# A change to a kernel

A Trainium2 kernel in Tile. Each change is traced through the code before it is run; then its result is given, and at the end why.

## The inputs

From the reference program:

~~~python
kernel_name = 'mk_adaln_d1_jaxref_r8_f4a0f6'
~~~

The reference program's inputs, by name, type and shape:

~~~text
L0_attn_x: float32 [2, 1024, 256]
L0_attn_Wq: float32 [256, 2048]
L0_attn_bq: float32 [2048]
L0_attn_Wk: float32 [256, 2048]
L0_attn_bk: float32 [2048]
L0_attn_Wv: float32 [256, 2048]
L0_attn_bv: float32 [2048]
L0_attn_Wo: float32 [2048, 256]
L0_attn_bo: float32 [256]
L0_ffn_wq_gate: int32 [704, 256]
L0_ffn_s_gate: float32 [704]
L0_ffn_wq_up: int32 [704, 256]
L0_ffn_s_up: float32 [704]
L0_ffn_wq_down: int32 [256, 704]
L0_ffn_s_down: float32 [256]
L0_c: float32 [2, 256]
L0_wmod: float32 [256, 1536]
~~~

## The kernel

This version passes the check below.

~~~python
from contextlib import ExitStack
import numpy as np
import concourse.bass as bass
import concourse.tile as tile
from concourse import mybir
from concourse.bass import ts
from concourse.masks import make_identity
from concourse._compat import with_exitstack
F32 = mybir.dt.float32
I32 = mybir.dt.int32
AF = mybir.ActivationFunctionType
ALU = mybir.AluOpType
PSUM = bass.MemoryType.PSUM
P = 128
B, S, D = 2, 1024, 256
H, DH = 16, 128
HID = 704
NT = S // P
KC = D // P
HG = 2
NG = H // HG
NF = (HID + P - 1) // P
QB = 512
NB = S // QB
EPS = 1e-5
ZERO_POINT = 128.0
SCALE = DH ** -0.5
MASKED = -1e37
FLT_MAX = float(np.finfo(np.float32).max)
@with_exitstack
def adaln_block(ctx: ExitStack, tc: tile.TileContext, a, cos_d, sin_d, out):
    nc = tc.nc
    pool = lambda name, bufs, **k: ctx.enter_context(tc.tile_pool(name=name, bufs=bufs, **k))
    const = pool("const", 1)
    small = pool("small", 6)
    xnp = pool("xn", 5)
    fpool = pool("f", 2)
    ps_tr = pool("ps_tr", 2, space=PSUM)
    ps_mm = pool("ps_mm", 2, space=PSUM)
    ps_sc = pool("ps_sc", 2, space=PSUM)
    x = [const.tile([P, NT, D], F32, name=f"x{b}") for b in range(B)]
    x_d = a["L0_attn_x"]
    rows = const.tile([66, P], F32, name="rows")
    nc.gpsimd.memset(rows, 0.0)
    R_BQ, R_BK, R_BV, R_C, R_SD, R_SG, R_SU = 0, 16, 32, 48, 52, 54, 60
    def load_x(b, eng):
        for q in range(4):
            eng.dma_start(
                x[b][:, 2 * q : 2 * q + 2, :],
                x_d[b, 2 * q * P : (2 * q + 2) * P, :].rearrange("(t p) d -> p t d", p=P),
            )
    load_x(0, nc.sync)
    for r, name in ((R_BQ, "L0_attn_bq"), (R_BK, "L0_attn_bk"), (R_BV, "L0_attn_bv")):
        nc.scalar.dma_start(rows[r : r + H, :], a[name].rearrange("(h p) -> h p", p=P))
    nc.scalar.dma_start(rows[R_C : R_C + 4, :], a["L0_c"].rearrange("b (k p) -> (b k) p", p=P))
    nc.scalar.dma_start(rows[R_SD : R_SD + 2, :], a["L0_ffn_s_down"].rearrange("(k p) -> k p", p=P))
    full = (HID // P) * P
    for r, name in ((R_SG, "L0_ffn_s_gate"), (R_SU, "L0_ffn_s_up")):
        nc.scalar.dma_start(rows[r : r + NF - 1, :], a[name][:full].rearrange("(k p) -> k p", p=P))
        nc.scalar.dma_start(
            rows[r + NF - 1 : r + NF, : HID - full],
            a[name][full:].rearrange("(k p) -> k p", k=1),
        )
    ident = const.tile([P, P], F32, name="ident")
    make_identity(nc, ident)
    mask = const.tile([P, NT, P], F32, name="mask")
    nc.gpsimd.memset(mask, 0.0)
    nc.gpsimd.affine_select(
        out=mask[:, NT - 1, :],
        in_=mask[:, NT - 1, :],
        compare_op=ALU.is_ge,
        fill=MASKED,
        base=0,
        pattern=[[-1, P]],
        channel_multiplier=1,
    )
    eps_t = const.tile([P, 1], F32, name="eps_t")
    nc.gpsimd.memset(eps_t, EPS)
    ones = const.tile([P, P], F32, name="ones")
    nc.gpsimd.memset(ones, 1.0)
    cols = const.tile([P, 66], F32, name="cols")
    modT = const.tile([P, 4, KC, B], F32, name="modT")
    gate = {
        (n, b): const.tile([P, D], F32, name=f"g{n}{b}") for n in ("a", "b") for b in range(B)
    }
    bo_bc = const.tile([P, D], F32, name="bo_bc")
    nc.scalar.dma_start(bo_bc, a["L0_attn_bo"].rearrange("(o d) -> o d", o=1).to_broadcast([P, D]))
    bvacc = const.tile([P, D], F32, name="bvacc")
    nc.gpsimd.memset(bvacc, 0.0)
    wmod = fpool.tile([P, KC, 6 * D], F32, tag="f", name="wmod")
    for k in range(KC):
        nc.scalar.dma_start(wmod[:, k, :], a["L0_wmod"][k * P : (k + 1) * P, :])
    pt = ps_tr.tile([P, 512], F32, tag="tr", name="pt_cols")
    nc.tensor.transpose(pt[:, :66], rows, ident[:66, :66])
    nc.vector.tensor_copy(cols, pt[:, :66])
    sc = const.tile([P, B, KC], F32, name="sc")
    nc.scalar.activation(sc.rearrange("p b k -> p (b k)"), cols[:, R_C : R_C + 4], AF.Silu)
    sc_bc = fpool.tile([P, B, KC, P], F32, tag="f", name="sc_bc")
    for b in range(B):
        for k in range(KC):
            nc.vector.tensor_scalar(sc_bc[:, b, k, :], ones, sc[:, b, k : k + 1], None, ALU.mult)
    pm = ps_mm.tile([P, 512], F32, tag="mm", name="pm")
    for n, m in enumerate((0, 1, 3, 4)):
        for f in range(KC):
            at = (n * KC + f) * B
            for k in range(KC):
                nc.tensor.matmul(
                    pm[:, at : at + B],
                    wmod[:, k, m * D + f * P : m * D + (f + 1) * P],
                    sc[:, :, k],
                    start=(k == 0),
                    stop=(k == KC - 1),
                )
    nc.vector.tensor_copy(modT.rearrange("p n f b -> p (n f b)"), pm[:, : 4 * KC * B])
    for n in (1, 3):
        nc.vector.tensor_scalar(modT[:, n], modT[:, n], 1.0, None, ALU.add)
    for n, m in (("a", 2), ("b", 5)):
        for b in range(B):
            pg = ps_mm.tile([P, 512], F32, tag="mm", name=f"pg_{n}{b}")
            for k in range(KC):
                nc.tensor.matmul(
                    pg[:, :D],
                    sc_bc[:, b, k, :],
                    wmod[:, k, m * D : (m + 1) * D],
                    start=(k == 0),
                    stop=(k == KC - 1),
                )
            sgn = xnp.tile([P, D], F32, tag="xn", name=f"sgn_{n}{b}")
            nc.vector.tensor_scalar(sgn, pg[:, :D], 0.0, 2.0, ALU.is_ge, ALU.mult)
            mag = xnp.tile([P, D], F32, tag="xn", name=f"mag_{n}{b}")
            nc.vector.tensor_scalar(mag, pg[:, :D], -1.0, None, ALU.mult)
            nc.vector.scalar_tensor_tensor(mag, pg[:, :D], 0.25, mag, ALU.max, ALU.max)
            nc.vector.scalar_tensor_tensor(gate[n, b], sgn, -1.0, mag, ALU.add, ALU.mult)
    hpool = pool("hT", 1)
    wpool = pool("w", 2)
    vpool = pool("v", 2)
    qkpool = pool("qk", 2)
    rot = pool("rot", 2)
    ppool = pool("p", 4)
    ptpool = pool("pT", 1)
    opool = pool("attnT", 2)
    h2pool = pool("h2", 1)
    spool = pool("s", 2)
    ypool = pool("y", 2)
    cos_t = hpool.tile([P, S], F32, name="cos_t")
    sin_t = hpool.tile([P, S], F32, name="sin_t")
    stats = {}
    def ln_stats(b, name):
        mv = small.tile([P, NT, 2], F32, tag="mv", name=f"mv_{name}{b}", bufs=2)
        for t in range(NT):
            st = small.tile([P, 6], F32, tag="st", name=f"st_{name}{b}_{t}")
            nc.vector.bn_stats(st, x[b][:, t, :])
            nc.vector.bn_aggr(mv[:, t, :], st)
        rstd = small.tile([P, NT], F32, tag="rstd", name=f"rstd_{name}{b}", bufs=2)
        nc.scalar.activation(rstd, mv[:, :, 1], AF.Sqrt, bias=eps_t)
        nc.vector.reciprocal(rstd, rstd)
        stats[b, name] = mv, rstd
    xns = {}
    def ln_scale(b, name, blk):
        mv, rstd = stats[b, name]
        for t in range(4 * blk, 4 * blk + 4):
            xn = xnp.tile([P, D], F32, tag="xn", name=f"xn_{name}{b}_{t}")
            nc.vector.tensor_scalar(
                xn, x[b][:, t, :], mv[:, t, 0:1], rstd[:, t : t + 1], ALU.subtract, ALU.mult
            )
            xns[b, name, t] = xn
    def ln_turn(b, name, blk, which, dest):
        for f in range(KC):
            pt = ps_tr.tile([P, 512], F32, tag="tr", name=f"ptx_{name}{b}_{blk}_{f}")
            for j in range(4):
                nc.tensor.transpose(
                    pt[:, ts(j, P)], xns[b, name, 4 * blk + j][:, ts(f, P)], ident
                )
            nc.vector.tensor_scalar(
                dest[:, f, :],
                pt,
                modT[:, which + 1, f, b : b + 1],
                modT[:, which, f, b : b + 1],
                ALU.mult,
                ALU.add,
            )
    wT = {n: const.tile([P, KC, HID], F32, name=f"w{n}T") for n in ("gate", "up")}
    wdT = [const.tile([P, NF, D], F32, name=f"wdT{b}") for b in range(B)]
    deqs = {}
    def ffn_weight_load(n, r_s):
        raw = fpool.tile([P, NF, D], I32, tag="f", name=f"raw_{n}")
        src = a[f"L0_ffn_wq_{n}"]
        nc.scalar.dma_start(raw[:, : NF - 1, :], src[:full].rearrange("(c p) d -> p c d", p=P))
        nc.scalar.dma_start(raw[: HID - full, NF - 1, :], src[full:])
        deq = fpool.tile([P, NF, D], F32, tag="f", name=f"deq_{n}")
        for c in range(NF):
            m = min(P, HID - c * P)
            nc.gpsimd.tensor_scalar(
                deq[:m, c, :],
                raw[:m, c, :],
                -ZERO_POINT,
                cols[:m, r_s + c : r_s + c + 1],
                ALU.add,
                ALU.mult,
            )
        deqs[n] = deq
    def ffn_weight_turn(n, k):
        for c0, c1 in ((0, 4), (4, NF)):
            pt = ps_tr.tile([P, 512], F32, tag="tr", name=f"ptw_{n}{k}{c0}")
            for c in range(c0, c1):
                m = min(P, HID - c * P)
                nc.tensor.transpose(
                    pt[:, (c - c0) * P : (c - c0) * P + m], deqs[n][:m, c, ts(k, P)], ident[:m, :m]
                )
            w = min(c1 * P, HID) - c0 * P
            nc.scalar.copy(wT[n][:, k, c0 * P : c0 * P + w], pt[:, :w])
    def ffn_down_load():
        raw = fpool.tile([P, KC, HID], I32, tag="f", name="raw_down")
        nc.scalar.dma_start(raw, a["L0_ffn_wq_down"].rearrange("(k p) h -> p k h", p=P))
        deq = fpool.tile([P, KC, NF * P], F32, tag="f", name="deq_down")
        nc.gpsimd.memset(deq[:, :, HID:], 0.0)
        for k in range(KC):
            nc.gpsimd.tensor_scalar(
                deq[:, k, :HID],
                raw[:, k, :],
                -ZERO_POINT,
                cols[:, R_SD + k : R_SD + k + 1],
                ALU.add,
                ALU.mult,
            )
        deqs["down"] = deq
    def ffn_down_turn(c0):
        pt = ps_tr.tile([P, 512], F32, tag="tr", name=f"ptw_down{c0}")
        for c in range(c0, c0 + 2):
            for k in range(KC):
                nc.tensor.transpose(
                    pt[:, (c - c0) * D + k * P : (c - c0) * D + (k + 1) * P],
                    deqs["down"][:, k, ts(c, P)],
                    ident,
                )
        for b in range(B):
            nc.vector.tensor_tensor(
                wdT[b][:, c0 : c0 + 2, :],
                pt.rearrange("p (c d) -> p c d", c=2),
                gate["b", b].unsqueeze(1).to_broadcast([P, 2, D]),
                ALU.mult,
            )
    hT = {}
    def load_proj(b, g):
        w = {}
        for n in ("q", "k", "v"):
            t = wpool.tile([P, KC, HG * DH], F32, tag=f"w{n}", name=f"w{n}_{b}{g}")
            nc.sync.dma_start(
                t, a[f"L0_attn_W{n}"][:, ts(g, HG * DH)].rearrange("(k p) n -> p k n", p=P)
            )
            w[n] = t
        weights[b, g] = w
    def load_out(b, g):
        t = wpool.tile([P, HG, D], F32, tag="wo", name=f"wo_{b}{g}")
        nc.sync.dma_start(
            t, a["L0_attn_Wo"][ts(g, HG * DH), :].rearrange("(h p) d -> p h d", p=P)
        )
        if b == 0:
            for h in range(HG):
                c = R_BV + g * HG + h
                bw = small.tile([P, D], F32, tag="bw", name=f"bw_{g}{h}", bufs=2)
                nc.gpsimd.tensor_scalar(bw, t[:, h, :], cols[:, c : c + 1], None, ALU.mult)
                nc.gpsimd.tensor_tensor(bvacc, bvacc, bw, ALU.add)
        for h in range(HG):
            nc.gpsimd.tensor_tensor(t[:, h, :], t[:, h, :], gate["a", b], ALU.mult)
        weights[b, g]["o"] = t
    gbo = {}
    def bias_row():
        pb = ps_mm.tile([P, 512], F32, tag="mm", name="pbias")
        nc.tensor.matmul(pb[:, :D], ones, bvacc, start=True, stop=True)
        nc.vector.tensor_tensor(bo_bc, pb[:, :D], bo_bc, ALU.add)
        for b in range(B):
            gbo[b] = const.tile([P, D], F32, name=f"gbo{b}")
            nc.gpsimd.tensor_tensor(gbo[b], gate["a", b], bo_bc, ALU.mult)
    def add_bias(b, t):
        nc.gpsimd.tensor_tensor(x[b][:, t, :], x[b][:, t, :], gbo[b], ALU.add)
    vs, qks, outs, dens, rdens, probs, pTs = {}, {}, {}, {}, {}, {}, {}
    weights = {}
    def project_v(b, g, t):
        if t == 0:
            vs[b, g] = vpool.tile([P, NT, HG * DH], F32, tag="v", name=f"v_{b}{g}")
        pv = ps_mm.tile([P, 512], F32, tag="mm", name=f"pv_{b}{g}{t}")
        for j in range(2):
            n, r = divmod(t + j, QB // P)
            for k in range(KC):
                nc.tensor.matmul(
                    pv[:, ts(j, HG * DH)],
                    hT[b, n][:, k, ts(r, P)],
                    weights[b, g]["v"][:, k, :],
                    start=(k == 0),
                    stop=(k == KC - 1),
                )
        nc.scalar.copy(vs[b, g][:, t : t + 2, :].rearrange("p t d -> p (t d)"), pv)
    def project_qk(u, s, n):
        b, g, h = u
        head = g * HG + h
        if n == 0:
            qks[u, s] = qkpool.tile([P, S], F32, tag=f"{s}T", name=f"{s}T_{b}{g}{h}")
        dst = qks[u, s]
        pq = ps_mm.tile([P, 512], F32, tag="mm", name=f"p{s}_{b}{g}{h}{n}")
        for k in range(KC):
            nc.tensor.matmul(
                pq,
                weights[b, g][s][:, k, ts(h, DH)],
                hT[b, n][:, k, :],
                start=(k == 0),
                stop=(k == KC - 1),
            )
        c = (R_BQ if s == "q" else R_BK) + head
        sl, half = ts(n, QB), DH // 2
        r1 = rot.tile([P, QB], F32, tag="r1", name=f"r1_{s}{b}{g}{h}{n}")
        for to, of in ((slice(0, half), slice(half, DH)), (slice(half, DH), slice(0, half))):
            nc.vector.scalar_tensor_tensor(
                r1[to], pq[of], cols[of, c : c + 1], sin_t[of, sl], ALU.add, ALU.mult
            )
        nc.vector.scalar_tensor_tensor(
            dst[:, sl], pq, cols[:, c : c + 1], cos_t[:, sl], ALU.add, ALU.mult
        )
        nc.gpsimd.tensor_tensor(dst[:, sl], dst[:, sl], r1, ALU.add)
    def score(u, i):
        b, g, h = u
        tag = f"{b}{g}{h}{i}"
        qT, kT = qks[u, "q"], qks[u, "k"]
        L = (i + 1) * P
        if i == 0:
            dens[u] = small.tile([P, NT], F32, tag="den", name=f"den_{tag}", bufs=2)
            rdens[u] = small.tile([P, NT], F32, tag="rden", name=f"rden_{tag}", bufs=2)
        ps = ps_sc.tile([P, S], F32, tag="sc", name=f"ps_{tag}")
        for c in range(0, L, 512):
            e = min(L, c + 512)
            nc.tensor.matmul(ps[:, c:e], qT[:, ts(i, P)], kT[:, c:e], start=True, stop=True)
        nmax = small.tile([P, 1], F32, tag="nmax", name=f"nmax_{tag}")
        nc.vector.tensor_tensor_reduce(
            ps[:, :L],
            ps[:, :L],
            mask[:, NT - 1 - i :, :].rearrange("p t k -> p (t k)"),
            -SCALE,
            FLT_MAX,
            ALU.add,
            ALU.min,
            nmax,
        )
        return ps, nmax
    def expo(u, i, ps, nmax):
        b, g, h = u
        tag = f"{b}{g}{h}{i}"
        L = (i + 1) * P
        p = ppool.tile([P, S], F32, tag="p", name=f"p_{tag}")
        nc.scalar.activation(
            p[:, :L], ps[:, :L], AF.Exp, bias=nmax, scale=-1.0, accum_out=dens[u][:, i : i + 1]
        )
        probs[u, i] = p
    def turned(u, i):
        b, g, h = u
        tag = f"{b}{g}{h}{i}"
        blk = i // 4
        if i % 4 == 0:
            pTs[u, blk] = ptpool.tile([P, 4 * (blk + 1), QB], F32, tag=f"pT{blk}", name=f"pT_{tag}")
        p = probs.pop((u, i))
        for c in range(0, i + 1, 4):
            e = min(i + 1, c + 4)
            pt = ps_tr.tile([P, 512], F32, tag="tr", name=f"pt_{tag}_{c}")
            for k in range(c, e):
                nc.tensor.transpose(pt[:, ts(k - c, P)], p[:, ts(k, P)], ident)
            nc.scalar.copy(
                pTs[u, blk][:, c:e, ts(i % 4, P)],
                pt[:, : (e - c) * P].rearrange("p (c q) -> p c q", q=P),
            )
    def values(u, blk):
        b, g, h = u
        if blk == 0:
            outs[u] = opool.tile([P, S], F32, tag="o", name=f"o_{b}{g}{h}")
        po = ps_mm.tile([P, 512], F32, tag="mm", name=f"po_{b}{g}{h}{blk}")
        last = 4 * blk + 3
        for k in range(last + 1):
            off = max(0, k - 4 * blk) * P
            nc.tensor.matmul(
                po[:, off:],
                vs[b, g][:, k, ts(h, DH)],
                pTs[u, blk][:, k, off:],
                start=(k == 0),
                stop=(k == last),
            )
        nc.scalar.copy(outs[u][:, ts(blk, QB)], po)
    def project_out(u, t):
        b, g, h = u
        if t == 0:
            nc.vector.reciprocal(rdens[u], dens[u])
        py = ps_mm.tile([P, 512], F32, tag="mm", name=f"py_{b}{g}{h}{t}")
        nc.tensor.matmul(
            py[:, :D], outs[u][:, ts(t, P)], weights[b, g]["o"][:, h, :], start=True, stop=True
        )
        nc.vector.scalar_tensor_tensor(
            x[b][:, t, :], py[:, :D], rdens[u][:, t : t + 1], x[b][:, t, :], ALU.mult, ALU.add
        )
    h2s, gTs = {}, {}
    def new_h2(b, blk):
        where, tag = (hpool, f"hT{blk}") if b else (h2pool, f"h2{blk}")
        h2s[b, blk] = where.tile([P, KC, QB], F32, tag=tag, name=f"h2_{b}{blk}")
        return h2s[b, blk]
    def hidden(b, blk, c):
        if c == 0:
            gTs[b, blk] = fpool.tile([P, NF, QB], F32, tag="f", name=f"gT_{b}{blk}")
        m = min(P, HID - c * P)
        pg = ps_sc.tile([P, S], F32, tag="sc", name=f"pgu_{b}{blk}{c}")
        for j, n in enumerate(("gate", "up")):
            for k in range(KC):
                nc.tensor.matmul(
                    pg[:m, ts(j, QB)],
                    wT[n][:, k, c * P : c * P + m],
                    h2s[b, blk][:, k, :],
                    start=(k == 0),
                    stop=(k == KC - 1),
                )
        sg = spool.tile([P, QB], F32, tag="sg", name=f"sg_{b}{blk}{c}")
        nc.scalar.activation(sg[:m], pg[:m, :QB], AF.Silu)
        nc.vector.tensor_tensor(gTs[b, blk][:m, c, :], sg[:m], pg[:m, QB:], ALU.mult)
    def down(b, blk, j):
        t = blk * 4 + j
        pd = ps_mm.tile([P, 512], F32, tag="mm", name=f"pd_{b}{t}")
        for c in range(NF):
            m = min(P, HID - c * P)
            nc.tensor.matmul(
                pd[:, :D],
                gTs[b, blk][:m, c, ts(j, P)],
                wdT[b][:m, c, :],
                start=(c == 0),
                stop=(c == NF - 1),
            )
        yo = ypool.tile([P, D], F32, tag="yo", name=f"yo_{b}{t}")
        nc.vector.tensor_tensor(yo, pd[:, :D], x[b][:, t, :], ALU.add)
        nc.sync.dma_start(out[b, ts(t, P), :], yo)
    units = [(b, g, h) for b in range(B) for g in range(NG) for h in range(HG)]
    N = len(units)
    def extras(n, i):
        if n == 3 and i == 2:
            ffn_weight_load("gate", R_SG)
        if n == 4 and i in (1, 5):
            ffn_weight_turn("gate", i // 4)
        if n == 5 and i == 2:
            ffn_weight_load("up", R_SU)
        if n == 6 and i in (1, 5):
            ffn_weight_turn("up", i // 4)
        if n == 7 and i == 2:
            ffn_down_load()
        if n == 8 and i in (1, 3, 5):
            ffn_down_turn(i - 1)
        if n == 13 and i == 6:
            ln_stats(1, "a")
        if n == 14 and i in (4, 6):
            ln_scale(1, "a", i // 2 - 2)
        if n == 14 and i in (5, 7):
            blk = i // 2 - 2
            hT[1, blk] = hpool.tile([P, KC, QB], F32, tag=f"hT{blk}", name=f"hT1_{blk}")
            ln_turn(1, "a", blk, 0, hT[1, blk])
        if n == 14 and i == 2:
            bias_row()
        if n == 15:
            add_bias(0, i)
        if n == 20:
            add_bias(1, i)
        if n == 17 and i == 0:
            ln_stats(0, "b")
        if n == 17 and i in (2, 4):
            ln_scale(0, "b", i // 2 - 1)
        if n == 17 and i in (3, 5):
            blk = i // 2 - 1
            ln_turn(0, "b", blk, 2, new_h2(0, blk))
    with tc.manual_schedule():
        load_proj(0, 0)
        nc.scalar.dma_start(cos_t, cos_d)
        nc.scalar.dma_start(sin_t, sin_d)
        load_out(0, 0)
        load_x(1, nc.sync)
        ln_stats(0, "a")
        for blk in range(NB):
            hT[0, blk] = hpool.tile([P, KC, QB], F32, tag=f"hT{blk}", name=f"hT0_{blk}")
            ln_scale(0, "a", blk)
            ln_turn(0, "a", blk, 0, hT[0, blk])
            for s in ("q", "k"):
                project_qk(units[0], s, blk)
        for t in range(0, NT, 2):
            project_v(0, 0, t)
        for n, u in enumerate(units):
            b, g, h = u
            prev = units[n - 1] if n else None
            nxt = units[n + 1] if n + 1 < N else None
            nb, ng = (b, g + 1) if g + 1 < NG else (b + 1, 0)
            more = nb < B
            if h == 0 and more:
                load_proj(nb, ng)
            for i in range(NT):
                ps, nmax = score(u, i)
                if i >= 2:
                    turned(u, i - 2)
                elif prev:
                    turned(prev, i + 6)
                expo(u, i, ps, nmax)
                extras(n, i)
                if i == 0 and nxt:
                    project_qk(nxt, "q", 0)
                    project_qk(nxt, "k", 0)
                if i == 1 and nxt:
                    project_qk(nxt, "q", 1)
                if i == 2 and prev:
                    values(prev, 1)
                if i == 3 and nxt:
                    project_qk(nxt, "k", 1)
                if i in (3, 4, 5) and prev:
                    for t in ((0, 1), (2, 3, 4), (5, 6, 7))[i - 3]:
                        project_out(prev, t)
                if i == 6:
                    values(u, 0)
                if i == 6 and h == 0 and more:
                    load_out(nb, ng)
                if i in (5, 7) and more:
                    project_v(nb, ng, 4 * h + i - 5)
        u = units[-1]
        turned(u, 6)
        hidden(0, 0, 0)
        turned(u, 7)
        hidden(0, 0, 1)
        values(u, 1)
        hidden(0, 0, 2)
        hidden(0, 0, 3)
        for t in range(NT):
            project_out(u, t)
        hidden(0, 0, 4)
        ln_stats(1, "b")
        ln_scale(1, "b", 0)
        hidden(0, 0, 5)
        for c in range(NF):
            hidden(0, 1, c)
            if c in (1, 2, 3, 4):
                down(0, 0, c - 1)
        ln_turn(1, "b", 0, 2, new_h2(1, 0))
        ln_scale(1, "b", 1)
        for c in range(NF):
            hidden(1, 0, c)
            if c in (1, 2, 3, 4):
                down(0, 1, c - 1)
        ln_turn(1, "b", 1, 2, new_h2(1, 1))
        for c in range(NF):
            hidden(1, 1, c)
            if c in (1, 2, 3, 4):
                down(1, 0, c - 1)
        for j in range(4):
            down(1, 1, j)
_INS = [
    "L0_attn_x", "L0_attn_Wq", "L0_attn_bq", "L0_attn_Wk", "L0_attn_bk", "L0_attn_Wv",
    "L0_attn_bv", "L0_attn_Wo", "L0_attn_bo", "L0_ffn_wq_gate", "L0_ffn_s_gate",
    "L0_ffn_wq_up", "L0_ffn_s_up", "L0_ffn_wq_down", "L0_ffn_s_down", "L0_c", "L0_wmod",
]
def _rotary_tables():
    f = np.float32
    inv = f(1.0) / f(10000.0) ** (np.arange(0, DH, 2, dtype=f) / f(DH))
    pos = np.outer(np.arange(S, dtype=f), inv).T
    cos, sin = np.cos(pos), np.sin(pos)
    return (
        np.ascontiguousarray(np.concatenate([cos, cos]).astype(f)),
        np.ascontiguousarray(np.concatenate([sin, -sin]).astype(f)),
    )
def kernel(**inputs):
    import concourse.bacc as bacc
    from concourse.bass_utils import run_bass_kernel_spmd
    nc = bacc.Bacc(
        "TRN2", target_bir_lowering=False, num_devices=1, dynamic_dma_scratch_size=4096
    )
    arrays, args = {}, {}
    def given(name, v):
        v = np.ascontiguousarray(v)
        arrays[name] = v
        return nc.dram_tensor(name, v.shape, mybir.dt.from_np(v.dtype), kind="ExternalInput").ap()
    for name in _INS:
        args[name] = given(f"in_{name}", inputs[name])
    cos, sin = _rotary_tables()
    cos_d, sin_d = given("rotary_cos", cos), given("rotary_sin", sin)
    out = nc.dram_tensor("out_0", (B, S, D), F32, kind="ExternalOutput").ap()
    with tile.TileContext(nc) as tc:
        adaln_block(tc, args, cos_d, sin_d, out)
    r = run_bass_kernel_spmd(nc, [arrays], core_ids=[0])
    return r.results[0]["out_0"]
~~~

## The check

Each version is built for the chip and then run in the instruction-level simulator with its race detector on. The run must end, and the outputs must be finite and agree with the reference within bounds. A version can fail by a data race, a semaphore race, a deadlock, NaN or inf, wrong values, a read of memory that it has not written, or a refusal by the build. The simulator fills memory that was never written with NaN and refuses most reads of bytes that still belong to an earlier tile. Tile gives a tile its slot at its first write; tiles of one tag take their slots in the order in which the code first writes them, while other ready work may be reordered; a deadlock over slots is found when the kernel is built. The race detector takes semaphore waits and drains, with what follows from them, as order. Queue order serves between TensorE's matmuls and transposes, except in the row-tile case below; on another engine it does not order a compute instruction's write after an earlier compute instruction's read, whatever the distance. It also counts as data races, when nothing orders them, two engines on one PSUM bank and 32-partition quadrant, reads included; two matmuls from different row tiles of one tiling mode into one bank and quadrant; and two Pool instructions in which different Q7 cores both read or both write the same 16 partitions, the cores being counted from each operand's start partition. A wait on an engine's compute instruction covers its earlier compute instructions. Most reads of SBUF or PSUM bytes last written under another tensor's name are refused, padding included.

## Change 1, to the kernel above

~~~diff
--- before.py
+++ after.py
@@ -33,10 +33,9 @@
     pool = lambda name, bufs, **k: ctx.enter_context(tc.tile_pool(name=name, bufs=bufs, **k))
     const = pool("const", 1)
     small = pool("small", 6)
-    xnp = pool("xn", 5)
+    xnp = pool("xn", 4)
     fpool = pool("f", 2)
-    ps_tr = pool("ps_tr", 2, space=PSUM)
-    ps_mm = pool("ps_mm", 2, space=PSUM)
+    ps_mm = pool("ps_mm", 4, space=PSUM)
     ps_sc = pool("ps_sc", 2, space=PSUM)
     x = [const.tile([P, NT, D], F32, name=f"x{b}") for b in range(B)]
     x_d = a["L0_attn_x"]
@@ -90,7 +89,7 @@
     wmod = fpool.tile([P, KC, 6 * D], F32, tag="f", name="wmod")
     for k in range(KC):
         nc.scalar.dma_start(wmod[:, k, :], a["L0_wmod"][k * P : (k + 1) * P, :])
-    pt = ps_tr.tile([P, 512], F32, tag="tr", name="pt_cols")
+    pt = ps_mm.tile([P, 512], F32, tag="mm", name="pt_cols")
     nc.tensor.transpose(pt[:, :66], rows, ident[:66, :66])
     nc.vector.tensor_copy(cols, pt[:, :66])
     sc = const.tile([P, B, KC], F32, name="sc")
@@ -136,12 +135,10 @@
     vpool = pool("v", 2)
     qkpool = pool("qk", 2)
     rot = pool("rot", 2)
-    ppool = pool("p", 4)
+    ppool = pool("p", 3)
     ptpool = pool("pT", 1)
     opool = pool("attnT", 2)
     h2pool = pool("h2", 1)
-    spool = pool("s", 2)
-    ypool = pool("y", 2)
     cos_t = hpool.tile([P, S], F32, name="cos_t")
     sin_t = hpool.tile([P, S], F32, name="sin_t")
     stats = {}
@@ -166,7 +163,7 @@
             xns[b, name, t] = xn
     def ln_turn(b, name, blk, which, dest):
         for f in range(KC):
-            pt = ps_tr.tile([P, 512], F32, tag="tr", name=f"ptx_{name}{b}_{blk}_{f}")
+            pt = ps_mm.tile([P, 512], F32, tag="mm", name=f"ptx_{name}{b}_{blk}_{f}")
             for j in range(4):
                 nc.tensor.transpose(
                     pt[:, ts(j, P)], xns[b, name, 4 * blk + j][:, ts(f, P)], ident
@@ -201,7 +198,7 @@
         deqs[n] = deq
     def ffn_weight_turn(n, k):
         for c0, c1 in ((0, 4), (4, NF)):
-            pt = ps_tr.tile([P, 512], F32, tag="tr", name=f"ptw_{n}{k}{c0}")
+            pt = ps_mm.tile([P, 512], F32, tag="mm", name=f"ptw_{n}{k}{c0}")
             for c in range(c0, c1):
                 m = min(P, HID - c * P)
                 nc.tensor.transpose(
@@ -225,7 +222,7 @@
             )
         deqs["down"] = deq
     def ffn_down_turn(c0):
-        pt = ps_tr.tile([P, 512], F32, tag="tr", name=f"ptw_down{c0}")
+        pt = ps_mm.tile([P, 512], F32, tag="mm", name=f"ptw_down{c0}")
         for c in range(c0, c0 + 2):
             for k in range(KC):
                 nc.tensor.transpose(
@@ -350,42 +347,59 @@
             p[:, :L], ps[:, :L], AF.Exp, bias=nmax, scale=-1.0, accum_out=dens[u][:, i : i + 1]
         )
         probs[u, i] = p
+    t32 = [const.tile([P, 4 * 2 * NT * 32], F32, name=f"t32_{j}") for j in range(2)]
+    for t in t32:
+        nc.gpsimd.memset(t, 0.0)
+    turns = [0]
     def turned(u, i):
         b, g, h = u
-        tag = f"{b}{g}{h}{i}"
         blk = i // 4
+        KT = 4 * (blk + 1)
+        J = 4 if blk == 0 else 2
+        t = t32[turns[0] % 2].rearrange("p (c j k b) -> p c j k b", c=4, j=J, k=KT)
+        p = probs.pop((u, i))
+        nc.vector.transpose(
+            t[:, :, i % J, : i + 1, :].rearrange("p c k b -> p k c b"),
+            p[:, : (i + 1) * P].rearrange("p (k c a) -> p k c a", c=4, a=32),
+        )
         if i % 4 == 0:
-            pTs[u, blk] = ptpool.tile([P, 4 * (blk + 1), QB], F32, tag=f"pT{blk}", name=f"pT_{tag}")
-        p = probs.pop((u, i))
-        for c in range(0, i + 1, 4):
-            e = min(i + 1, c + 4)
-            pt = ps_tr.tile([P, 512], F32, tag="tr", name=f"pt_{tag}_{c}")
-            for k in range(c, e):
-                nc.tensor.transpose(pt[:, ts(k - c, P)], p[:, ts(k, P)], ident)
-            nc.scalar.copy(
-                pTs[u, blk][:, c:e, ts(i % 4, P)],
-                pt[:, : (e - c) * P].rearrange("p (c q) -> p c q", q=P),
-            )
-    def values(u, blk):
+            pTs[u, blk] = ptpool.tile(
+                [P, 4, 4, KT, 32], F32, tag=f"pT{blk}", name=f"pT_{b}{g}{h}{blk}"
+            )
+        if i % J < J - 1:
+            return
+        at = i % 4 + 1 - J
+        for c in range(4):
+            for r in range(4):
+                nc.sync.dma_start(
+                    pTs[u, blk][32 * c : 32 * c + 32, r, at : at + J], t[32 * r : 32 * r + 32, c]
+                )
+        turns[0] += 1
+    pos = {}
+    def values(u, blk, k0, k1):
         b, g, h = u
-        if blk == 0:
+        if blk == 0 and k0 == 0:
             outs[u] = opool.tile([P, S], F32, tag="o", name=f"o_{b}{g}{h}")
-        po = ps_mm.tile([P, 512], F32, tag="mm", name=f"po_{b}{g}{h}{blk}")
+        if k0 == 0:
+            pos[u, blk] = ps_mm.tile([P, 512], F32, tag="mm", name=f"po_{b}{g}{h}{blk}")
+        po = pos[u, blk]
         last = 4 * blk + 3
-        for k in range(last + 1):
-            off = max(0, k - 4 * blk) * P
+        pT = pTs[u, blk].rearrange("p r i k b -> p i r k b")
+        for k in range(k0, k1):
+            off = max(0, k - 4 * blk)
             nc.tensor.matmul(
-                po[:, off:],
+                po[:, off * P :],
                 vs[b, g][:, k, ts(h, DH)],
-                pTs[u, blk][:, k, off:],
+                pT[:, off:, :, k, :],
                 start=(k == 0),
                 stop=(k == last),
             )
-        nc.scalar.copy(outs[u][:, ts(blk, QB)], po)
+        if k1 == last + 1:
+            nc.scalar.copy(outs[u][:, ts(blk, QB)], po)
     def project_out(u, t):
         b, g, h = u
-        if t == 0:
-            nc.vector.reciprocal(rdens[u], dens[u])
+        if t % 4 == 0:
+            nc.vector.reciprocal(rdens[u][:, t : t + 4], dens[u][:, t : t + 4])
         py = ps_mm.tile([P, 512], F32, tag="mm", name=f"py_{b}{g}{h}{t}")
         nc.tensor.matmul(
             py[:, :D], outs[u][:, ts(t, P)], weights[b, g]["o"][:, h, :], start=True, stop=True
@@ -412,7 +426,7 @@
                     start=(k == 0),
                     stop=(k == KC - 1),
                 )
-        sg = spool.tile([P, QB], F32, tag="sg", name=f"sg_{b}{blk}{c}")
+        sg = ppool.tile([P, QB], F32, tag="p", name=f"sg_{b}{blk}{c}")
         nc.scalar.activation(sg[:m], pg[:m, :QB], AF.Silu)
         nc.vector.tensor_tensor(gTs[b, blk][:m, c, :], sg[:m], pg[:m, QB:], ALU.mult)
     def down(b, blk, j):
@@ -427,7 +441,7 @@
                 start=(c == 0),
                 stop=(c == NF - 1),
             )
-        yo = ypool.tile([P, D], F32, tag="yo", name=f"yo_{b}{t}")
+        yo = rot.tile([P, D], F32, tag="r1", name=f"yo_{b}{t}")
         nc.vector.tensor_tensor(yo, pd[:, :D], x[b][:, t, :], ALU.add)
         nc.sync.dma_start(out[b, ts(t, P), :], yo)
     units = [(b, g, h) for b in range(B) for g in range(NG) for h in range(HG)]
@@ -447,8 +461,8 @@
             ffn_down_turn(i - 1)
         if n == 13 and i == 6:
             ln_stats(1, "a")
-        if n == 14 and i in (4, 6):
-            ln_scale(1, "a", i // 2 - 2)
+        if n == 14 and i in (3, 6):
+            ln_scale(1, "a", i // 3 - 1)
         if n == 14 and i in (5, 7):
             blk = i // 2 - 2
             hT[1, blk] = hpool.tile([P, KC, QB], F32, tag=f"hT{blk}", name=f"hT1_{blk}")
@@ -479,7 +493,7 @@
             ln_turn(0, "a", blk, 0, hT[0, blk])
             for s in ("q", "k"):
                 project_qk(units[0], s, blk)
-        for t in range(0, NT, 2):
+        for t in (0, 2):
             project_v(0, 0, t)
         for n, u in enumerate(units):
             b, g, h = u
@@ -491,39 +505,38 @@
                 load_proj(nb, ng)
             for i in range(NT):
                 ps, nmax = score(u, i)
-                if i >= 2:
-                    turned(u, i - 2)
+                if i >= 1:
+                    turned(u, i - 1)
                 elif prev:
-                    turned(prev, i + 6)
+                    turned(prev, NT - 1)
                 expo(u, i, ps, nmax)
                 extras(n, i)
-                if i == 0 and nxt:
-                    project_qk(nxt, "q", 0)
-                    project_qk(nxt, "k", 0)
-                if i == 1 and nxt:
-                    project_qk(nxt, "q", 1)
-                if i == 2 and prev:
-                    values(prev, 1)
-                if i == 3 and nxt:
-                    project_qk(nxt, "k", 1)
+                if i in (1, 3, 4, 6) and nxt:
+                    project_qk(nxt, *{1: ("q", 0), 3: ("k", 0), 4: ("q", 1), 6: ("k", 1)}[i])
                 if i in (3, 4, 5) and prev:
-                    for t in ((0, 1), (2, 3, 4), (5, 6, 7))[i - 3]:
+                    values(prev, 1, *((0, 2), (2, 4), (4, 8))[i - 3])
+                if i == 7:
+                    values(u, 0, 0, 4)
+                if i in (0, 2):
+                    if h == 0:
+                        project_v(b, g, 4 + i)
+                    elif more:
+                        project_v(nb, ng, i)
+                if prev:
+                    for t in ((0,), (1,), (2,), (3,), (), (4,), (5,), (6, 7))[i]:
                         project_out(prev, t)
-                if i == 6:
-                    values(u, 0)
-                if i == 6 and h == 0 and more:
+                if i == 7 and h == 0 and more:
                     load_out(nb, ng)
-                if i in (5, 7) and more:
-                    project_v(nb, ng, 4 * h + i - 5)
         u = units[-1]
-        turned(u, 6)
         hidden(0, 0, 0)
         turned(u, 7)
+        for t in range(4):
+            project_out(u, t)
         hidden(0, 0, 1)
-        values(u, 1)
+        values(u, 1, 0, 8)
         hidden(0, 0, 2)
         hidden(0, 0, 3)
-        for t in range(NT):
+        for t in range(4, NT):
             project_out(u, t)
         hidden(0, 0, 4)
         ln_stats(1, "b")
~~~

### Trace

1. The diff, hunk by hunk.
 - Pools: `xn` 5→4. `ps_tr` is gone and `ps_mm` goes 2→4.
 - `pt_cols` and the `ln_turn`, weight and down transposes move to tag `mm`.
 - `p` 4→3. `s` and `y` are removed.
 - Two `t32` const tiles are added. `turned` becomes a Vector block transpose plus 16 DMAs per group.
 - `pTs` gets shape [P,4,4,KT,32]. `values` is split over k. The reciprocal is done in halves.
 - `sg` moves to tag `p`, `yo` to tag `r1`.
 - `ln_scale(1,"a",·)` moves to i=3,6. The main loop and tail are rescheduled.

2. PSUM: `ps_mm` takes 4 x 1 bank, `ps_sc` 2 x [P,1024] fp32 = 4 banks. The total is 8 of 8.

3. Does SBUF fit? Bytes per partition, with small tiles rounded to 32.
 - const: x 16384, rows 512, ident 512, mask 4096, eps 32, ones 512, cols 288, modT 64, gate 4096, bo_bc 1024, bvacc 1024, sc 32, wT 11264, wdT 12288, gbo 2048, t32 16384. Sum 70560.
 - small: mv 128, st 192, rstd 64, bw 2048, den 64, rden 64, nmax 192. Sum 2752.
 - xn 4096, f 24576, hT pool 16384, w 16384, v 16384, qk 16384, r1 4096, p 12288, pT 8192+16384, o 8192, h2 8192.
 - Total 224864. Active memory is 229376; less `dynamic_dma_scratch_size=4096` that leaves 225280. It fits with at most 416 bytes to spare. The previous total, 219744, already exceeded 208 KiB, so the reduced scratch is what counts. Hidden builder constants could only matter beyond 416 bytes.

4. Is the block transpose right? The Trainium skill's VectorE page says the DVE transposes independent 32x32 blocks, SBUF to SBUF. The input is viewed as `(k c a)` and the output as [k,c,b]. So t[32r+a, c, j, k, b] = p[32r+b, 128k+32c+a]. Counts match: 32·4·(i+1) each side. Both operands start at partition 0 and have at most three free dims. fp32 in and out are the same dtype.

5. DMA: `pTs[32c:32c+32, r, at:at+J] <- t[32r:32r+32, c]`. Both sides are [32,J,KT,32]. This gives pT[32c+a, r, i, k, b] = p[query 32r+b, key 128k+32c+a]. The partition comes from dim 0 alone. `values` views it as `p i r k b`; fixing k gives columns i,r,b = 128i+32r+b, the query order of `po`. For off=3 this is [P,1,4,32], 128 columns, against `po[:, 384:]`, also 128. The moving operand has three free dims and at most 512 elements. The output stays two-dimensional while rhs is four-dimensional; element counts agree, and no printed line shows whether the builder wants equal ranks.

6. Group arithmetic. Block 0: KT=4, J=4, i=0,1,2 return, i=3 sends at=0. Block 1: KT=8, J=2, i=5 sends at=0, i=7 sends at=2. Both views hold 2048 elements, the size of `t32`. `turns` advances 0,1,2 per unit, so one group's transposes all use one buffer, and the next group uses the other.

7. Are unwritten parts read? For i=0 only k=0 of t is written, yet the DMA copies all KT. `nc.gpsimd.memset(t, 0.0)` wrote every byte under the same tile name, so it is finite; later remains are old probabilities. Does a stale value reach a product? The matmul with k reads only local i ≥ k-4·blk, thus k ≤ global i, which the transpose wrote. Closed by `pT[:, off:, :, k, :]`.

8. Overwriting t two groups later waits for the 16 DMAs through Tile's overlap tracking, and the matmuls wait for the DMAs writing pT. The DMAs of one group write disjoint (c,r) parts, so completion order among them is irrelevant.

9. pT slots, one each. pT0 of u is first written in `turned(u,3)` at i=4; the previous unit's `values(·,0)` ran at its i=7. pT1 of u is first written in `turned(u,5)` at i=6; `values(prev,1)` ends at i=5. prev's last DMA is issued at i=0, before its reads at 3. Order holds.

10. Does `po`, open across iterations, deadlock the mm tag? It is first written at i=3 and copied at i=5. Tiles after it, at n=4: `py` t=3, `pq` q1 at i=4, then at i=5 two `ptw` from extras, before the last `values`. That is four tiles against three remaining slots. Under strict rotation the fourth would want `po`'s slot, whose copy comes later. But Tile allocates from a free pool, and `py` is consumed by the Vector update at i=3, long before. So at most `po` and recent tiles are live, and the fourth can take the slot of `py`. n=6 and n=17 have the same count. The case closes if a freed slot may be taken out of turn, which the free pool provides.

11. Are all k of `values` ready? At n=0, v tiles 0..3 come from the prologue and 4..7 from i=0,2. For g=1, `project_v(0,1,0)` and `(0,1,2)` run at n=1, 4 and 6 at n=2 through `4 + i`. `values(u,0)` at n=2, i=7 needs 0..3, and block 1 follows in n=3. v(0,2) first writes at n=3 i=0, while v(0,0) was last read at n=2 i=5. Good.

12. hT reuse at n=14: hT[1,0] is written at i=5, after q0 (i=1) and k0 (i=3). hT[1,1] is written at i=7, after q1 (4), k1 (6) and `project_v(0,7,4/6)` (0,2). At n=15 v reads hT[1,0], at n=16 hT[1,1]. No cycle.

13. xn with 4 slots: n=14 scales at i=3, turns at 5, scales at 6, turns at 7; `i // 3 - 1` gives 0,1. n=17 alternates 2,3,4,5. The tail scales block 1 only after turning block 0. At most four are live.

14. Weights: w(0,2) loads at n=2 over w(0,0), whose last v read was n=0. wo(0,2) loads at n=2 i=7 after `project_out(prev,7)` in that same iteration. qT(nxt) at i=1 replaces unit n-1's, finished scoring.

15. Outputs: t=0 at i=0 uses columns within 0..511, copied at the previous i=7; t=4 at i=5 follows the block 1 copy. The tuple (0),(1),(2),(3),(),(4),(5),(6,7) covers eight tiles. The reciprocals at t=0 and t=4 read dens columns already accumulated. outs[u] takes the second slot at i=7 while prev's is read. x[0] is complete after n=16, before `ln_stats(0,"b")` at n=17.

16. Tail: `turned(u,6)` already ran at i=7; `turned(u,7)` sends the last group. `sg` takes one of three p slots while p7 holds another. Project_out 0..3 needs only block 0; 4..7 follow `values(u,1,0,8)`. `yo` uses idle r1 slots.

17. Weighing: no certain fault was met. The riskiest new access is the whole-KT DMA out of t32, closed by the memset and the causal `off`. Remaining doubts are the 416-byte margin, the open `po` slot, and builder acceptance of the ranks. A pass is forecast.

Verdict before the run: it passes the check (chance of passing: 73 in 100).

### Result

The version passed the check.

## Why change 1 passed

A near version deadlocked:

~~~text
DeadlockException: Deadlock detected!
Tile v_02_706 (needed by I-712, InstTensorCopy from kernel.py::290) is waiting for a slot of tag 'v' of pool 'v' (bufs=2); all of that tag's slots are held by v_00_348, v_01_387.
Tile ps_0103_757 (needed by I-758, InstMatmult from kernel.py::328) is waiting for a slot of tag 'sc' of pool 'ps_sc' (bufs=2); all of that tag's slots are held by ps_0101_717, ps_0102_736.
If the tiles on a line above must be live at the same time, raise bufs= for their tag or give some of them another tag.
  line 591, in kernel: with tile.TileContext(nc) as tc:
~~~

From that version to this one (the hunks that bear on the fault; one other is left out):

~~~diff
--- before.py
+++ after.py
@@ -494,5 +494,5 @@
             for s in ("q", "k"):
                 project_qk(units[0], s, blk)
-        for t in range(0, NT, 2):
+        for t in (0, 2):
             project_v(0, 0, t)
         for n, u in enumerate(units):
@@ -518,13 +518,14 @@
                 if i == 7:
                     values(u, 0, 0, 4)
-                if more and not (b != nb and h == 0):
-                    at = {0: 0, 2: 2, 5: 4, 7: 6}.get(i, NT)
-                    if at < (4 if b == nb else NT):
-                        project_v(nb, ng, at + (4 * h if b == nb else 0))
-                if i == 4 and h == 0 and more:
-                    load_out(nb, ng)
+                if i in (0, 2):
+                    if h == 0:
+                        project_v(b, g, 4 + i)
+                    elif more:
+                        project_v(nb, ng, i)
                 if prev:
                     for t in ((0,), (1,), (2,), (3,), (), (4,), (5,), (6, 7))[i]:
                         project_out(prev, t)
+                if i == 7 and h == 0 and more:
+                    load_out(nb, ng)
         u = units[-1]
         hidden(0, 0, 0)
~~~

Change 1 could most easily have broken at the two `v` slots. `values(prev, 1, ...)` still reads the old group's `v` at i=3, 4 and 5, so the group after next must not be written before then. The passing loop writes `project_v(b, g, 4 + i)` when `h == 0`, the second half of a tile already held. It opens a new one only through `project_v(nb, ng, i)` at h=1. Thus v_02 is first written at n=3, i=0, after v_00's last read at n=2, i=5.

The near version called `project_v(nb, ng, ...)` at h=0 too, so v_02 was wanted at n=2, i=0. The message shows its copy waiting on v_00 and v_01. That copy is on ScalarE, ahead of the `expo` calls that free ps_0101 and ps_0102. So ps_0103 (n=2, i=3) gets no slot, and `values(prev, 1, ...)`, which would free v_00, is issued behind that score. The cycle closes. The rule comes from the message and the issue order in the code.

One DMA per `c`, with its source viewed as `"(r a) j k b -> a r (j k b)"`, would step partitions in a later dim. The Trainium skill's DMA page says such a pattern mis-addresses. The 16 separate DMAs avoid it.

The trace in hindsight. The forecast was right. Step 11 decided it: "v(0,2) first writes at n=3 i=0, while v(0,0) was last read at n=2 i=5" is exactly the order the near version broke. The SBUF sum recounts to 224864 of 225280, and the four tiles after `po` in step 10 recount too. Step 10 leaned on free-pool allocation, and step 5 left open whether the builder wants equal ranks. The build and simulator pass settles both, and that the pools fit, for this builder; it proves nothing about the chip. The closing list of risks named `t32`, `po`, margin and ranks, not the `v` slots that the near version exposed.

To carry over. When a hand-ordered schedule delays the last reads of a rotating tile, place the first write of the tile that reuses its slot after those reads, and follow any copy waiting for the slot through its engine's queue to the other slots that queue frees.
